# A change to a kernel

A Trainium2 kernel in raw Bass. Each change is traced through the code before it is run; then its result is given, and at the end why.

## The inputs

From the reference program:

~~~python
kernel_name = 'mk_flamingo_gated_d2_seqx_r8_696e46'
~~~

The reference program's inputs, by name, type and shape:

~~~text
x: float32 [4, 256, 256]
ctx_1024: float32 [4, 256, 128]
g_xattn: float32 [2]
g_ffn: float32 [2]
L0_xattn_Wq: float32 [128, 128]
L0_xattn_bq: float32 [128]
L0_xattn_Wk: float32 [128, 128]
L0_xattn_bk: float32 [128]
L0_ffn_w_gate_up: float32 [2048, 256]
L0_ffn_w_proj: float32 [256, 1024]
L1_xattn_in_proj_w: float32 [256, 128]
L1_xattn_conv_w: float32 [256, 4]
L1_xattn_conv_b: float32 [256]
L1_xattn_x_proj_w: float32 [40, 256]
L1_xattn_dt_proj_w: float32 [256, 8]
L1_xattn_dt_proj_b: float32 [256]
L1_xattn_A_log: float32 [256, 16]
L1_xattn_D: float32 [256]
L1_ffn_router_weight: float32 [256, 64]
L1_ffn_gate_proj: float32 [64, 256, 96]
L1_ffn_up_proj: float32 [64, 256, 96]
L1_ffn_down_proj: float32 [64, 96, 256]
~~~

## The kernel

This version passes the check below. Parts that the changes do not touch are left out, as marked.

~~~python
from contextlib import ExitStack
import numpy as np
import concourse.bass as bass
from concourse import mybir
ALU = mybir.AluOpType
ACT = mybir.ActivationFunctionType
AX = mybir.AxisListType
F32 = mybir.dt.float32
BF16 = mybir.dt.bfloat16
F16 = mybir.dt.float16
I32 = mybir.dt.int32
U32 = mybir.dt.uint32
P = 128
B, L, D, C = 4, 256, 256, 128
TOK = B * L
NT = TOK // P
H = 1024
HC = H // P
GROUP = 64
DI, DS, DR, DC = 256, 16, 8, 4
XD = DR + 2 * DS
E, I, TOPK, CAP = 64, 96, 8, 128
HI, LO = 16, 8
GE = 8
RING = 16
PRE = 16
NX = 8
LN_EPS = 1e-5
RMS_EPS = float(np.finfo(np.float32).eps)
NACC = 4
AROWS = TOK + P
XW = D + E
def part(ap, *dims, offset=0):
    return bass.AP(tensor=ap.tensor, offset=ap.offset + offset, ap=[list(ap.ap[0])] + [list(d) for d in dims])
class Semaphores:
    def __init__(self, sem):
# ... lines 37 to 49 left out
        self.st_bc = sem("st_bc")
        self.sp_l = sem("sp_l")
        self.delta_sb = sem("delta_sb")
# ... lines 53 to 59 left out
        self.m_y_ps = sem("m_y_ps")
        self.cb_out = sem("cb_out")
        self.st_out = sem("st_out")
        self.c_fix = sem("c_fix")
        self.c_ident = sem("c_ident")
        self.c_pad = sem("c_pad")
        self.ln_stats = sem("ln_stats")
        self.ln_v = sem("ln_v")
        self.ln_r = sem("ln_r")
        self.q_md = sem("q_md")
        self.q_sg = sem("q_sg")
        self.q_ms = sem("q_ms")
        self.attT_ps = sem("attT_ps")
        self.scan_ok = sem("scan_ok")
        self.y_ok = sem("y_ok")
        self.hsq_ok = sem("hsq_ok")
        self.acc_ok = sem("acc_ok")
        self.ss_sb = sem("ss_sb")
        self.coef_ok = sem("coef_ok")
        self.tab_ps = sem("tab_ps")
        self.m_idx = sem("m_idx")
        self.m_ye = sem("m_ye")
        self.idx_ok = sem("idx_ok")
        self.m_go = sem("m_go")
        self.ctxT_ps = sem("ctxT_ps")
        self.ctxT_sb = sem("ctxT_sb")
        self.wT_ps = sem("wT_ps")
        self.wT_sb = sem("wT_sb")
        self.tg_sb = sem("tg_sb")
        self.Aneg = sem("Aneg")
        self.xin_ps = sem("xin_ps")
        self.xin_sb = sem("xin_sb")
        self.q_cast = sem("q_cast")
        self.conv = sem("conv")
        self.u_sb = sem("u_sb")
        self.xn1T_ps = sem("xn1T_ps")
        self.xn1T_sb = sem("xn1T_sb")
        self.xd_ps = sem("xd_ps")
        self.dt_ps = sem("dt_ps")
        self.sp_abs = sem("sp_abs")
        self.sp_relu = sem("sp_relu")
        self.sp_exp = sem("sp_exp")
        self.sp_ln = sem("sp_ln")
        self.qk_ps = sem("qk_ps")
        self.qk_sb = sem("qk_sb")
        self.en_max = sem("en_max")
        self.att_exp = sem("att_exp")
        self.attT_sb = sem("attT_sb")
        self.quantT_ps = sem("quantT_ps")
        self.xn2T_ps = sem("xn2T_ps")
        self.q_done = sem("q_done")
        self.xs_hi = sem("xs_hi")
        self.xs_r = sem("xs_r")
        self.xs_mid = sem("xs_mid")
        self.dA_ok = sem("dA_ok")
# ... lines 115 to 120 left out
        self.xn4T_ps = sem("xn4T_ps")
        self.xn4T_sb = sem("xn4T_sb")
        self.r_sub = sem("r_sub")
        self.r_exp = sem("r_exp")
        self.m_hT = sem("m_hT")
        self.m_gu_ps = sem("m_gu_ps")
        self.m_sg = sem("m_sg")
        self.m_hT_ps = sem("m_hT_ps")
        self.en_ps = sem("en_ps")
        self.att_n = sem("att_n")
        self.xm_ps = sem("xm_ps")
        self.x1_sb = sem("x1_sb")
        self.xs_lo = sem("xs_lo")
        self.ss_ps = sem("ss_ps")
        self.y2_sb = sem("y2_sb")
        self.yT_ps = sem("yT_ps")
        self.y1_sb = sem("y1_sb")
        self.x3_sb = sem("x3_sb")
        self.lg_ps = sem("lg_ps")
        self.r_maskb = sem("r_maskb")
        self.pos_ps = sem("pos_ps")
        self.oh_ok = sem("oh_ok")
        self.diag_ok = sem("diag_ok")
        self.idx_ps = sem("idx_ps")
        self.idx_step = sem("idx_step")
        self.m_xT_ps = sem("m_xT_ps")
        self.m_xT = sem("m_xT")
        self.m_hh = sem("m_hh")
        self.q_scales = sem("q_scales")
        self.q_ndd = sem("q_ndd")
        self.q_rd = sem("q_rd")
        self.sp_c = sem("sp_c")
        self.du_sb = sem("du_sb")
        self.att_r = sem("att_r")
        self.hpart_ok = sem("hpart_ok")
        self.x2_sb = sem("x2_sb")
        self.r_soft = sem("r_soft")
        self.r_top = sem("r_top")
        self.r_rep = sem("r_rep")
        self.r_mask = sem("r_mask")
        self.r_topsum = sem("r_topsum")
        self.r_slot = sem("r_slot")
        self.cb_sum = sem("cb_sum")
def build(nc, x, ctx_in, g_xattn, g_ffn, Wq, bq, Wk, bk, w_gate_up, w_proj, in_proj_w, conv_w, conv_b,
          x_proj_w, dt_proj_w, dt_proj_b, A_log, D_skip, router_w, gate_proj, up_proj, down_proj, out):
    with ExitStack() as stack:
        def sb(name, shape, dt=F32):
            return stack.enter_context(nc.sbuf_tensor(name, shape, dt))
        def sem(name):
            return stack.enter_context(nc.semaphore(name))
        bank = [stack.enter_context(nc.psum_tensor(f"bank{i}", [P, 512], F32)) for i in range(8)]
        bc_rows = nc.dram_tensor("bc_rows", [XD, TOK], F32, kind="Internal").ap()
        routed = nc.dram_tensor("routed", [TOK, XW], F32, kind="Internal").ap()
        sums = nc.dram_tensor("sums", [NACC * AROWS, D], F32, kind="Internal").ap()
# ... lines 175 to 187 left out
        A_sb = sb("A_sb", [P, 2, DS])
        u = sb("u", [P, 2, TOK])
        xin = sb("xin", [P, 2, B, L + DC - 1])
        att = part(xin[:, 0, 0, 0:1], (L, NT), (1, L))
        delta = sb("delta", [P, 2, TOK])
        du = sb("du", [P, 2, TOK])
        bc_buf = sb("bc_buf", [P, 4, TOK])
        Bbc, Cbc = bc_buf[:, 0:2], bc_buf[:, 2:4]
# ... lines 196 to 206 left out
        ffn = sb("ffn", [P, 5, 512])
        hT, th_buf, hsq, acc_sq = ffn[:, 0], ffn[:, 1], ffn[:, 2], ffn[:, 3:5]
        xdbl = ffn[0:XD, 0:2].rearrange("p a b -> p (a b)")
        attT = ffn[:, 0:4].rearrange("p a (b m) -> p (a b) m", m=L)
        ARENA = RING * (2 * 2 * I + D)
# ... lines 212 to 215 left out
        NQ = 16 * D + 2 * H
        q_raw = arena[:, 0:NQ]
        q_abs = arena[:, NQ:NQ + NQ // 2].bitcast(BF16)
        q_sign = xs[:, :, :, :].rearrange("p a b c -> p (a b c)")
        q_r = arena[:, NQ // 2:NQ].bitcast(BF16)
        ssm_flat = ssm[:, :, :, :].rearrange("p a b c -> p (a b c)")
        q_nd = ssm_flat[:, 0:NQ // 2].bitcast(BF16)
        q_m = ssm_flat[:, NQ // 2:NQ].bitcast(BF16)
        NG = NQ // GROUP
        q_sum = sb("q_sum", [P, NG])
        q_scale = sb("q_scale", [P, 2, NG], BF16)
        stats = sb("stats", [P, NT, 6])
        mv = sb("mv", [P, NT, 2])
        ssum = sb("ssum", [P, NT])
        rstd = sb("rstd", [P, NT])
        nmax = sb("nmax", [P, NT])
        asum = sb("asum", [P, NT])
        rasum = sb("rasum", [P, NT])
        coef = sb("coef", [P, NT])
# ... lines 235 to 248 left out
        zero_f = sb("zero_f", [P, D])
        def grid(base, k, dt=F32):
            v = part(base, (1, NT * E), offset=k * NT * E)
            return (v if dt is F32 else v.bitcast(dt)).rearrange("p (j e) -> p j e", e=E)
# ... lines 253 to 269 left out
        xeT = part(ssm_flat, (D, 2), (1, D), offset=2560)
        sg = part(ssm_flat, (P, 2), (1, I), offset=3072)
        hh = part(ssm_flat, (P, 2), (1, I), offset=3584)
        hhT = part(ssm_flat, (P, 2), (1, P), offset=4096)
        ye = part(ssm_flat, (D, NX), (1, D), offset=4608)
        idx2 = sb("idx2", [P, NX, 2], I32)
        comb = part(arena[:, 0:1], (NACC * 2 * D, NT // 2), (2 * D, NACC), (1, 2 * D))
        csum = sb("csum", [P, 2, D])
        res = xnT[:, :, :].rearrange("p a (b d) -> p (a b) d", d=D)
        s = Semaphores(sem)
        ld_moe = [sem(f"ld_moe{k}") for k in range(2)]
        m_gather = [sem(f"m_gather{k}") for k in range(NX)]
        m_scatter = [sem(f"m_scatter{k}") for k in range(NX)]
        ld_comb = [sem(f"ld_comb{k}") for k in range(4)]
        block = stack.enter_context(nc.Block())
        ld_bc = [s.ld_bc0, s.ld_bc1]
        halves = range(2)
        xn = [xw[:, j, 0:D] for j in range(NT)]
        @block.sync
        def _(sp):
            sp.dma_start(ctx_sb[:, :, :], ctx_in.rearrange("b (h p) c -> p (b h) c", p=P)).then_inc(s.ld_ctx, 16)
            sp.dma_start(w_small[:, :, :], in_proj_w.rearrange("(h p) d -> p h d", p=P)).then_inc(s.ld_ssmw, 16)
# ... lines 292 to 305 left out
            sp.wait_ge(s.st_bc, 16)
            sp.wait_ge(s.sp_l, 2)
            sp.wait_ge(s.delta_sb, 2)
            def bc_load(n, b):
                for dst, row in ((Bbc, DR), (Cbc, DR + DS)):
                    src = bc_rows[row:row + 1, :]
                    src = bass.AP(tensor=src.tensor, offset=src.offset + n * TOK, ap=[[0, P], [1, TOK]])
                    sp.dma_start(dst[:, b, :], src).then_inc(ld_bc[b], 16)
            def moe_load(b, e):
                slot = e % RING
                for k, w in enumerate((gate_proj, up_proj)):
                    sp.dma_start(w_gu[:, k, bass.ds(slot, 2), :],
                                 w[bass.ds(e, 2)].rearrange("e (p t) i -> p e (t i)", t=2)).then_inc(ld_moe[b], 16)
                sp.dma_start(w_dn[:, bass.ds(slot, 2), :],
                             down_proj[bass.ds(e, 2)].rearrange("e i d -> i e d")).then_inc(ld_moe[b], 16)
            bc_load(0, 0)
            bc_load(1, 1)
            for th in halves:
                with sp.Fori(0, 4 if th == 0 else 3) as i:
                    for b in range(2):
                        if th == 0:
                            sp.wait_ge(s.quantT_sb, 6)
                            moe_load(b, i * 4 + 2 * b)
                        sp.wait_ge(s.dBu_ok, (i * 2 + (th * 8 + b + 1)) * 2)
                        sp.wait_ge(s.prod_ok, (i * 2 + (th * 8 + b + 2)) * 2)
                        bc_load(i * 2 + (th * 8 + b + 2), b)
            for k in range(2):
# ... lines 333 to 360 left out
        def _(pool):
# ... lines 362 to 376 left out
            pool.iota(row_of[:, :], [[1, NT]], base=1, channel_multiplier=NT, allow_small_or_imprecise_dtypes=True).then_inc(s.c_ident, 1)
            pool.memset(tok_i[:, E:E + NX], 0).then_inc(s.c_ident, 1)
            pool.memset(zero_f[:, :], 0.0).then_inc(s.c_misc, 1)
            def ln_rstd(n):
                pool.wait_ge(s.ln_stats, 16 * n)
                pool.tensor_single_scalar(rstd[:, :], mv[:, :, 1], LN_EPS, op=ALU.add).then_inc(s.ln_v, 1)
                pool.wait_ge(s.ln_v, n)
                pool.tensor_tensor(rstd[:, :], rstd[:, :], mhalf[:, :], ALU.pow).then_inc(s.ln_r, 1)
            ln_rstd(1)
            pool.wait_ge(s.q_md, 1)
            pool.wait_ge(s.q_sg, 1)
            pool.tensor_tensor(q_sign, q_sign, q_m, ALU.mult).then_inc(s.q_ms, 1)
            ln_rstd(2)
            pool.wait_ge(s.attT_ps, B)
            for h in halves:
                pool.memset(hc_prod[:, h, :], 0.0).then_inc(s.prod_ok, 1)
            for th in halves:
                with pool.Fori(0, 4) as i:
                    for b in range(2):
                        step = i * 2 + (th * 8 + b)
                        pool.wait_ge(ld_bc[b], (i * 32) + (th * 4 + 1) * 32)
                        for h in halves:
                            pool.wait_ge(s.scan_ok, step * 2 + (h + 3))
                            pool.wait_ge(s.y_ok, step * 2 + (h + 1))
                            pool.tensor_tensor(hc_prod[:, h, :], hs[:, h, :], Cbc[:, b, :], ALU.mult).then_inc(s.prod_ok, 1)
                        pool.wait_ge(s.hsq_ok, step + 2)
                        pool.wait_ge(s.acc_ok, step + 2)
                        pool.tensor_tensor(acc_sq[:, th, :], acc_sq[:, th, :], hsq, ALU.add).then_inc(s.acc_ok, 1)
            pool.wait_ge(s.ss_sb, 1)
            pool.tensor_tensor(coef[:, :], ssum[:, :], mhalf[:, :], ALU.pow).then_inc(s.coef_ok, 1)
# ... lines 407 to 409 left out
            pool.wait_ge(s.tab_ps, GE)
            def gather(k):
                pool.wait_ge(s.ld_routed, 16)
                pool.indirect_dma_start(out=xe[:, k, :], out_offset=None, in_=routed,
                                        in_offset=bass.IndirectOffsetOnAxis(ap=idx2[:, k, 0:1], axis=0)).then_inc(m_gather[k], 16)
# ... lines 415 to 417 left out
            pool.wait_ge(s.zfill, 16)
            def pool_experts(i):
                for k in range(NX):
                    pool.wait_ge(s.m_ye, i * NX + (k + 2))
# ... lines 422 to 427 left out
                    pool.indirect_dma_start(out=sums, out_offset=bass.IndirectOffsetOnAxis(ap=idx2[:, k, 1:2], axis=0),
                                            in_=ye[:, k, :], in_offset=None, compute_op=ALU.add).then_inc(m_scatter[k], 16)
                    pool.wait_ge(s.m_idx, i * NX + (NX + k + 1))
                    pool.sem_inc(s.m_go, 1)
# ... lines 432 to 439 left out
        def _(act):
            act.dma_start(xp_sb, x_proj_w).then_inc(s.ld_ssmw, 16)
            act.dma_start(dtw_sb, dt_proj_w.rearrange("(h p) r -> p h r", p=P)).then_inc(s.ld_ssmw, 16)
            act.dma_start(conv_sb[:, :, :], conv_w.rearrange("(h p) k -> p h k", p=P)).then_inc(s.ld_cols, 16)
            act.dma_start(A_sb[:, :, :], A_log.rearrange("(h p) n -> p h n", p=P)).then_inc(s.ld_cols, 16)
            for k, v in enumerate((conv_b, dt_proj_b, D_skip)):
                act.dma_start(vec_rows[2 * k:2 * k + 2, :], v.rearrange("(h p) -> h p", p=P)).then_inc(s.ld_ssmw, 16)
# ... lines 447 to 450 left out
            NCOLS = 16 * 4
            for b in range(2):
                act.wait_ge(s.ctxT_ps, b + 1)
                act.activation(ctxT[:, b * 512:(b + 1) * 512], bank[b][:, :], ACT.Copy).then_inc(s.ctxT_sb, 1)
            act.wait_ge(s.wT_ps, 1)
            act.activation(inprojT[:, :], bank[2][:, 0:DI], ACT.Copy).then_inc(s.wT_sb, 1)
            act.activation(xprojT[:, :, :], part(bank[2][:, 0:1], (XD, 2), (1, XD), offset=DI), ACT.Copy).then_inc(s.wT_sb, 1)
            act.wait_ge(s.wT_ps, 2)
            act.activation(dtT[:, :], bank[3][0:DR, 0:DI], ACT.Copy).then_inc(s.wT_sb, 1)
            act.activation(cols[:, :], bank[3][:, DI:DI + 8], ACT.Copy).then_inc(s.wT_sb, 1)
            act.wait_ge(s.wT_ps, 3)
            act.activation(wqkT[:, :, :], part(bank[4][:, 0:1], (C, 2), (1, C)), ACT.Copy).then_inc(s.wT_sb, 1)
            act.wait_ge(s.ld_cols, NCOLS)
            act.activation(tg[:, :], gates[:, :], ACT.Tanh).then_inc(s.tg_sb, 1)
            act.activation(A_sb[:, :, :], A_sb[:, :, :], ACT.Exp).then_inc(s.Aneg, 1)
            act.wait_ge(s.c_pad, 1)
            for k in range(4):
                act.wait_ge(s.xin_ps, k + 1)
                act.activation(xin[:, k // 2, 2 * (k % 2):2 * (k % 2) + 2, DC - 1:], bank[(5, 6, 7, 0)[k]][:, :].rearrange("p (b l) -> p b l", l=L),
                               ACT.Copy).then_inc(s.xin_sb, 1)
            act.wait_ge(s.ld_quant, 16)
            act.wait_ge(s.ld_quant2, 16)
            act.activation(q_abs, q_raw, ACT.Abs).then_inc(s.q_cast, 1)
            act.activation(q_sign, q_raw, ACT.Sign).then_inc(s.q_sg, 1)
            for h in halves:
                act.wait_ge(s.conv, 4 * h + 4)
                act.activation(u[:, h, :], u[:, h, :], ACT.Silu).then_inc(s.u_sb, 1)
            for k in range(4):
                act.wait_ge(s.xn1T_ps, k + 1)
                act.activation(xnT[:, k // 2, (k % 2) * 512:(k % 2) * 512 + 512], bank[1 + k][:, :], ACT.Copy).then_inc(s.xn1T_sb, 1)
            for c in range(2):
                act.wait_ge(s.xd_ps, c + 1)
                act.activation(xdbl[:, c * 512:(c + 1) * 512], bank[5 + c][0:XD, :], ACT.Copy).then_inc(s.xd_sb, 1)
            for k in range(4):
                h, c = k // 2, k % 2
                act.wait_ge(s.dt_ps, k + 1)
                src = bank[(7, 0, 1, 2)[k]][:, :]
                act.activation(delta[:, h, c * 512:c * 512 + 512], src, ACT.Abs, bias=cols[:, 2 + h:3 + h]).then_inc(s.sp_abs, 1)
                act.activation(du[:, h, c * 512:c * 512 + 512], src, ACT.Relu, bias=cols[:, 2 + h:3 + h]).then_inc(s.sp_relu, 1)
            for h in halves:
                act.wait_ge(s.sp_abs, 2 * h + 2)
                act.activation(delta[:, h, :], delta[:, h, :], ACT.Exp, scale=-1.0).then_inc(s.sp_exp, 1)
            for h in halves:
                act.wait_ge(s.sp_exp, h + 1)
                act.activation(Cbc[:, h, :], delta[:, h, :], ACT.Ln, bias=1.0).then_inc(s.sp_ln, 1)
            for k in range(4):
                act.wait_ge(s.qk_ps, k + 1)
                act.activation((qT, kT)[k // 2][:, (k % 2) * 512:(k % 2) * 512 + 512], bank[3 + k][:, :], ACT.Identity,
                               bias=cols[:, 6 + k // 2:7 + k // 2]).then_inc(s.qk_sb, 1)
            for j in range(NT):
                act.wait_ge(s.en_max, 2 * (j // 2) + 2)
                act.activation(att[:, j, :], bank[(7, 0, 1, 2)[j // 2]][:, (j % 2) * L:(j % 2) * L + L], ACT.Exp, bias=nmax[:, j:j + 1],
                               accum_out=asum[:, j:j + 1]).then_inc(s.att_exp, 1)
            for b in range(B):
                act.wait_ge(s.attT_ps, b + 1)
                act.wait_ge(s.st_bc, 16)
                act.activation(attT[:, 2 * b:2 * b + 2, :], bank[3 + b][:, :].rearrange("p (a m) -> p a m", m=L), ACT.Copy).then_inc(s.attT_sb, 1)
            for k in range(6):
                act.wait_ge(s.quantT_ps, k + 1)
                src = bank[3 + k % 4][:, :].bitcast(BF16).rearrange("p (a m) -> p a m", m=P)
                if k < 4:
                    dst = part(wguT[:, 0, 0:1], (2 * H, 2), (P, 4), (1, P), offset=k * 4 * P)
                    act.activation(dst, src.rearrange("p (k a) m -> p k a m", k=2), ACT.Copy).then_inc(s.quantT_sb, 1)
                else:
                    act.activation(wpT[:, :, (k - 4) * P:(k - 4) * P + P], src, ACT.Copy).then_inc(s.quantT_sb, 1)
            for k in range(4):
                kc, c = k // 2, slice((k % 2) * 512, (k % 2) * 512 + 512)
                act.wait_ge(s.xn2T_ps, k + 1)
                act.wait_ge(s.q_done, 1)
                act.activation(xs[:, 0, kc, c], bank[(7, 0, 1, 2)[k]][:, :], ACT.Copy).then_inc(s.xs_hi, 1)
            for k in range(4):
                kc, c = k // 2, slice((k % 2) * 512, (k % 2) * 512 + 512)
                act.wait_ge(s.xs_r, k + 1)
                act.activation(xs[:, 1, kc, c], xnT[:, kc, c], ACT.Copy).then_inc(s.xs_mid, 1)
            act.sem_inc(s.hsq_ok, 1)
            act.wait_ge(s.Aneg, 2)
            act.wait_ge(s.delta_sb, 2)
            for th in halves:
                with act.Fori(0, 4) as i:
                    for b in range(2):
                        step = i * 2 + (th * 8 + b)
                        for h in halves:
                            act.wait_ge(s.scan_ok, step * 2 + (h + 1))
                            act.activation(part(dA[:, h, 0:1], (L, B), (1, L - 1), offset=1), part(delta[:, h, 0:1], (L, B), (1, L - 1), offset=1),
                                           ACT.Exp, scale=A_sb[:, h, bass.ds(step, 1)]).then_inc(s.dA_ok, 1)
                            if h == 0:
                                act.wait_ge(s.gu_ps, step + 1)
                                act.activation(th_buf, bank[7][:, :], ACT.Tanh, scale=0.5).then_inc(s.tanh_ok, 1)
                        act.wait_ge(s.h_ok, step + 2)
                        act.wait_ge(s.acc_ok, step + 2)
                        act.activation(hsq, hT, ACT.Square).then_inc(s.hsq_ok, 1)
                for k in range(2):
                    act.wait_ge(s.proj_ok, 8 * th + 9)
                    act.activation(xw[:, 4 * th + 2 * k:4 * th + 2 * k + 2, 0:D], bank[1 + k][:, :].rearrange("p (a m) -> p a m", m=D), ACT.Copy).then_inc(s.po_copy, 1)
            for h in halves:
                act.wait_ge(s.xn_sb, 3 * NT)
                act.activation(xnT[:, h, :].rearrange("p (b l) -> p b l", l=L), part(xw[:, 0, 0:1], (2 * XW, B), (1, L), offset=h * XW), ACT.Silu).then_inc(s.z_sb, 1)
            for k in range(4):
                act.wait_ge(s.xn4T_ps, k + 1)
                act.activation(xnT[:, k // 2, (k % 2) * 512:(k % 2) * 512 + 512], bank[1 + k][:, :], ACT.Copy).then_inc(s.xn4T_sb, 1)
            act.wait_ge(s.r_sub, 1)
            act.activation(prob[:, :, :], prob[:, :, :], ACT.Exp).then_inc(s.r_exp, 1)
            act.wait_ge(s.tab_ps, GE)
            act.sem_inc(s.m_hT, 1)
            act.sem_inc(s.m_ye, 1)
            def act_experts(i):
                for k in range(NX):
                    e = i * NX + k
                    act.wait_ge(s.m_gu_ps, e + 1)
                    act.activation(sg[:, k % 2, :], bank[2 + k % 2][:, 0:I], ACT.Silu).then_inc(s.m_sg, 1)
                    if not (isinstance(i, int) and i == 0 and k == 0):
                        act_result(i, (k - 1) % NX, e)
                    act.wait_ge(s.m_hT_ps, e + 2)
                    act.activation(hhT[0:I, k % 2, :], bank[4 + k % 2][0:I, 0:P], ACT.Copy).then_inc(s.m_hT, 1)
            def act_result(i, k, n):
                act.wait_ge(s.m_y_ps, n)
                act.wait_ge(s.idx_ok, n)
                act.activation(ye[:, k, :], bank[6 + k % 2][:, 0:D], ACT.Copy).then_inc(s.m_ye, 1)
            act_experts(0)
            with act.Fori(1, E // NX) as i:
                act_experts(i)
            act_result(0, NX - 1, E)
        @block.tensor
        def _(pe):
            pe.wait_ge(s.c_ident, 1)
            pe.wait_ge(s.ld_ctx, 16)
# ... lines 577 to 599 left out
            def transpose_tokens(n, banks, done):
                for kc in range(2):
                    for c in range(2):
                        for j in range(4):
                            pe.wait_ge(s.xn_sb, NT * (n - 1) + 4 * c + j + 1)
                            ins = pe.transpose(bank[banks[2 * kc + c]][:, j * P:j * P + P], xw[:, 4 * c + j, kc * P:kc * P + P], ident[:, :])
                        ins.then_inc(done, 1)
# ... lines 607 to 668 left out
            def state_sum(step):
                for h in halves:
                    pe.wait_ge(s.prod_ok, step * 2 + (h + 1))
                    for c in range(2):
                        ins = pe.matmul(bank[3 + 2 * h + c][:, :], ident[:, :], hc_prod[:, h, c * 512:c * 512 + 512],
                                        start=False, stop=False, skip_group_check=True)
                    ins.then_inc(s.y_ok, 1)
# ... lines 676 to 740 left out
            pe.sem_inc(s.m_hT_ps, 1)
            def turn_input(k, e):
                pe.wait_ge(m_gather[k], e)
                for t in range(2):
                    ins = pe.transpose(bank[k % 2][:, t * P:t * P + P], part(xe[:, k, 0:1], (2, P), offset=t), ident[:, :])
                ins.then_inc(s.m_xT_ps, 1)
            def down(k, slot, e):
                pe.wait_ge(s.m_hT, e + 2)
                pe.wait_ge(s.m_ye, e + 1)
                pe.matmul(bank[6 + k % 2][:, 0:D], hhT[0:I, k % 2, :], w_dn[:, bass.ds(slot, 1), :], start=True, stop=True).then_inc(s.m_y_ps, 1)
            def pe_experts(i):
                for k in range(NX):
                    if k % 2 == 0:
# ... lines 754 to 774 left out
        def _(dve):
            def layer_norm(n, ready):
                for j in range(NT):
                    ready(j)
                    dve.bn_stats(stats[:, j, :], x_res[:, j, :]).then_inc(s.ln_stats, 1)
                for j in range(NT):
                    dve.wait_ge(s.ln_stats, 16 * (n - 1) + j + 1)
                    ins = dve.bn_aggr(mv[:, j, :], stats[:, j, :])
                    ins.then_inc(s.ln_stats, 1)
                dve.wait_ge(s.ln_r, n)
                for j in range(NT):
                    dve.tensor_scalar(xn[j], x_res[:, j, :], mv[:, j, 0:1], rstd[:, j:j + 1], ALU.subtract, ALU.mult).then_inc(s.xn_sb, 1)
            dve.wait_ge(s.ld_x, 16)
            layer_norm(1, lambda j: None)
            dve.wait_ge(s.ld_cols, 16 * 4)
            dve.wait_ge(s.wT_sb, 4)
            for h in halves:
                dve.wait_ge(s.xin_sb, 2 * h + 2)
                ub = u[:, h, :].rearrange("p (b l) -> p b l", l=L)
                for k in range(DC):
                    src = xin[:, h, :, k:k + L]
                    if k == 0:
                        dve.tensor_scalar(ub, src, conv_sb[:, h, 0:1], cols[:, h:h + 1], ALU.mult, ALU.add).then_inc(s.conv, 1)
                    else:
                        dve.wait_ge(s.conv, 4 * h + k)
                        dve.scalar_tensor_tensor(out=ub, in0=src, scalar=conv_sb[:, h, k:k + 1], in1=ub, op0=ALU.mult, op1=ALU.add).then_inc(s.conv, 1)
            dve.wait_ge(s.Aneg, 1)
            dve.tensor_scalar(A_sb[:, :, :], A_sb[:, :, :], -1.0, None, ALU.mult).then_inc(s.Aneg, 1)
            qg = q_abs.rearrange("p (g n) -> p g n", n=GROUP)
            dve.wait_ge(s.q_cast, 1)
            dve.tensor_reduce(q_sum[:, :], qg, AX.X, ALU.add).then_inc(s.q_scales, 1)
            dve.wait_ge(s.q_scales, 1)
            dve.tensor_scalar(q_scale[:, 0, :], q_sum[:, :], 1.0 / GROUP, 1e-8, ALU.mult, ALU.max).then_inc(s.q_scales, 1)
            dve.wait_ge(s.q_scales, 2)
            dve.tensor_scalar(q_scale[:, 1, :], q_scale[:, 0, :], 0.5, None, ALU.mult).then_inc(s.q_scales, 1)
            def over_group(k):
                return part(q_scale[:, k, 0:1], (1, NG), (0, GROUP))
            ndg, mg = (t.rearrange("p (g n) -> p g n", n=GROUP) for t in (q_nd, q_m))
            dve.tensor_tensor(ndg, qg, over_group(0), ALU.subtract).then_inc(s.q_ndd, 1)
            dve.wait_ge(s.q_scales, 3)
            dve.tensor_tensor(mg, qg, over_group(1), ALU.is_gt).then_inc(s.q_md, 1)
            dve.wait_ge(s.q_ndd, 1)
            dve.wait_ge(s.q_sg, 1)
            dve.tensor_tensor(q_r, q_abs, q_nd, ALU.subtract).then_inc(s.q_rd, 1)
            for h in halves:
                dve.wait_ge(s.sp_exp, h + 1)
                dve.tensor_scalar(Bbc[:, h, :], delta[:, h, :], 1.0, None, ALU.add).then_inc(s.sp_c, 1)
                dve.wait_ge(s.sp_c, 2 * h + 1)
                dve.scalar_tensor_tensor(out=Bbc[:, h, :], in0=Bbc[:, h, :], scalar=-1.0, in1=delta[:, h, :], op0=ALU.add, op1=ALU.subtract).then_inc(s.sp_c, 1)
                dve.wait_ge(s.sp_c, 2 * h + 2)
                dve.wait_ge(s.sp_ln, h + 1)
                dve.tensor_tensor(Cbc[:, h, :], Cbc[:, h, :], Bbc[:, h, :], ALU.subtract).then_inc(s.sp_l, 1)
                dve.wait_ge(s.sp_l, h + 1)
                dve.tensor_tensor(delta[:, h, :], Cbc[:, h, :], du[:, h, :], ALU.add).then_inc(s.delta_sb, 1)
                dve.wait_ge(s.delta_sb, h + 1)
                dve.tensor_tensor(du[:, h, :], delta[:, h, :], u[:, h, :], ALU.mult).then_inc(s.du_sb, 1)
            for j in range(NT):
                dve.wait_ge(s.en_ps, 2 * (j // 2) + 2)
                dve.tensor_reduce(nmax[:, j:j + 1], bank[(7, 0, 1, 2)[j // 2]][:, (j % 2) * L:(j % 2) * L + L], AX.X, ALU.max, negate=True).then_inc(s.en_max, 1)
            for j in range(NT):
                dve.wait_ge(s.att_exp, j + 1)
                dve.reciprocal(rasum[:, j:j + 1], asum[:, j:j + 1]).then_inc(s.att_r, 1)
                dve.wait_ge(s.att_r, j + 1)
                dve.tensor_scalar(att[:, j, :], att[:, j, :], rasum[:, j:j + 1], None, ALU.mult).then_inc(s.att_n, 1)
            dve.wait_ge(s.q_ms, 1)
            dve.wait_ge(s.q_rd, 1)
            dve.tensor_tensor(q_r, q_r, q_sign, ALU.mult).then_inc(s.q_done, 1)
            dve.wait_ge(s.tg_sb, 1)
            for j in range(NT):
                dve.wait_ge(s.xm_ps, 2 * (j // 2) + 2)
                dve.scalar_tensor_tensor(out=x_res[:, j, :], in0=bank[(7, 0, 1, 2)[j // 2]][:, (j % 2) * L:(j % 2) * L + L], scalar=tg[:, 0:1],
                                         in1=x_res[:, j, :], op0=ALU.mult, op1=ALU.add).then_inc(s.x1_sb, 1)
            layer_norm(2, lambda j: dve.wait_ge(s.x1_sb, j + 1))
            for k in range(4):
                kc, c = k // 2, slice((k % 2) * 512, (k % 2) * 512 + 512)
                dve.wait_ge(s.xs_hi, k + 1)
                dve.tensor_tensor(xnT[:, kc, c], bank[(7, 0, 1, 2)[k]][:, :], xs[:, 0, kc, c], ALU.subtract).then_inc(s.xs_r, 1)
            for k in range(4):
                kc, c = k // 2, slice((k % 2) * 512, (k % 2) * 512 + 512)
                dve.wait_ge(s.xs_mid, k + 1)
                dve.tensor_tensor(xs[:, 2, kc, c], xnT[:, kc, c], xs[:, 1, kc, c], ALU.subtract).then_inc(s.xs_lo, 1)
            dve.sem_inc(s.h_ok, 1)
            dve.wait_ge(s.q_done, 1)
            for h in halves:
                dve.memset(part(dA[:, h, 0:1], (L, B), (1, 1)), 0.0).then_inc(s.scan_ok, 1)
            for th in halves:
                dve.memset(acc_sq[:, th, :], 0.0).then_inc(s.acc_ok, 1)
            for th in halves:
                with dve.Fori(0, 4) as i:
                    for b in range(2):
                        step = i * 2 + (th * 8 + b)
                        dve.wait_ge(ld_bc[b], (i * 32) + (th * 4 + 1) * 32)
                        for h in halves:
                            dve.wait_ge(s.scan_ok, step * 2 + (h + 1))
                            dve.tensor_tensor(dBu[:, h, :], du[:, h, :], Bbc[:, b, :], ALU.mult).then_inc(s.dBu_ok, 1)
                        for h in halves:
                            dve.wait_ge(s.dBu_ok, step * 2 + (h + 1))
                            dve.wait_ge(s.dA_ok, step * 2 + (h + 1))
                            dve.wait_ge(s.prod_ok, step * 2 + (h + 1))
                            dve.tensor_tensor_scan(hs[:, h, :], dA[:, h, :], dBu[:, h, :], 0.0, ALU.mult, ALU.add).then_inc(s.scan_ok, 1)
                            if h == 0:
                                dve.wait_ge(s.tanh_ok, step + 1)
                                dve.scalar_tensor_tensor(out=th_buf, in0=th_buf, scalar=1.0, in1=bank[7][:, :], op0=ALU.add, op1=ALU.mult).then_inc(s.hpart_ok, 1)
                                dve.wait_ge(s.hpart_ok, step + 1)
                                dve.wait_ge(s.hsq_ok, step + 1)
                                dve.wait_ge(s.proj_ok, step + 1)
                                dve.tensor_tensor(hT, th_buf, bank[0][:, :], ALU.mult).then_inc(s.h_ok, 1)
            dve.wait_ge(s.ss_ps, 1)
            dve.tensor_scalar(ssum[:, :], bank[7][:, 0:NT], 1.0 / (4 * H), RMS_EPS, ALU.mult, ALU.add).then_inc(s.ss_sb, 1)
            dve.wait_ge(s.coef_ok, 1)
            dve.tensor_scalar(coef[:, :], coef[:, :], 0.5, tg[:, 2:3], ALU.mult, ALU.mult).then_inc(s.coef_ok, 1)
            dve.wait_ge(s.coef_ok, 2)
            dve.wait_ge(s.po_copy, 4)
            for j in range(NT):
                dve.scalar_tensor_tensor(out=x_res[:, j, :], in0=xn[j], scalar=coef[:, j:j + 1], in1=x_res[:, j, :], op0=ALU.mult, op1=ALU.add).then_inc(s.x2_sb, 1)
            layer_norm(3, lambda j: dve.wait_ge(s.x2_sb, j + 1))
            dve.wait_ge(s.y_ok, 34)
# ... lines 892 to 900 left out
            for j in range(NT):
                dve.wait_ge(s.yT_ps, j // 2 + 1)
                dve.scalar_tensor_tensor(out=x_res[:, j, :], in0=bank[(7, 0, 1, 2)[j // 2]][:, (j % 2) * D:(j % 2) * D + D], scalar=tg[:, 1:2],
                                         in1=x_res[:, j, :], op0=ALU.mult, op1=ALU.add).then_inc(s.x3_sb, 1)
            layer_norm(4, lambda j: dve.wait_ge(s.x3_sb, j + 1))
            dve.wait_ge(s.lg_ps, 1)
            lg = bank[5][:, :].rearrange("p (j e) -> p j e", e=E)
            dve.tensor_reduce(nmax[:, :], lg, AX.X, ALU.max).then_inc(s.r_soft, 1)
            dve.wait_ge(s.r_soft, 1)
            dve.tensor_tensor(prob[:, :, :], lg, part(nmax[:, :], (1, NT), (0, E)), ALU.subtract).then_inc(s.r_sub, 1)
            dve.wait_ge(s.r_exp, 1)
            dve.tensor_reduce(asum[:, :], prob[:, :, :], AX.X, ALU.add).then_inc(s.r_soft, 1)
            dve.wait_ge(s.r_soft, 2)
            dve.reciprocal(rasum[:, :], asum[:, :]).then_inc(s.r_soft, 1)
            dve.wait_ge(s.r_soft, 3)
            dve.tensor_tensor(prob[:, :, :], prob[:, :, :], part(rasum[:, :], (1, NT), (0, E)), ALU.mult).then_inc(s.r_soft, 1)
            dve.wait_ge(s.r_soft, 4)
            for j in range(NT):
# ... lines 919 to 925 left out
            dve.wait_ge(s.r_mask, 1)
            dve.tensor_reduce(asum[:, :], top8[:, :, :], AX.X, ALU.add).then_inc(s.r_topsum, 1)
            dve.wait_ge(s.r_topsum, 1)
            dve.reciprocal(rasum[:, :], asum[:, :]).then_inc(s.r_topsum, 1)
            dve.wait_ge(s.r_topsum, 2)
            for j in range(NT):
                dve.scalar_tensor_tensor(out=xw[:, j, D:XW], in0=prob[:, j, :], scalar=rasum[:, j:j + 1], in1=mask[:, j, :], op0=ALU.mult, op1=ALU.mult).then_inc(s.r_w, 1)
            dve.wait_ge(s.pos_ps, 1)
            dve.tensor_scalar(pos[:, :, :], mask[:, :, :], -4096.0, 4096.0, ALU.mult, ALU.add).then_inc(s.r_slot, 1)
            dve.wait_ge(s.r_slot, 1)
            dve.tensor_tensor(pos_i[:, :, :], pos[:, :, :], bank[6][:, :].rearrange("p (j e) -> p j e", e=E), ALU.add).then_inc(s.r_slot, 1)
            dve.wait_ge(s.r_slot, 2)
            dve.tensor_scalar(hi_i[:, :, :], pos_i[:, :, :], 3, None, ALU.logical_shift_right).then_inc(s.r_slot, 1)
            dve.wait_ge(s.r_slot, 3)
            dve.tensor_copy(hi_lo[:, 0, :], hi_i[:, :, :].rearrange("p j e -> p (j e)")).then_inc(s.r_slot, 1)
            dve.tensor_scalar(pos_i[:, :, :], pos_i[:, :, :], LO - 1, None, ALU.bitwise_and).then_inc(s.r_slot, 1)
            dve.wait_ge(s.r_slot, 5)
            dve.tensor_copy(hi_lo[:, 1, :], pos_i[:, :, :].rearrange("p j e -> p (j e)")).then_inc(s.r_slot, 1)
# ... lines 944 to 949 left out
            for l in range(LO):
                for j in range(NT):
                    dve.tensor_scalar(oh_lo[:, l, j, :], hi_lo[:, 1, j * E:(j + 1) * E], float(l), row_of[:, j:j + 1],
                                      ALU.is_equal, ALU.mult).then_inc(s.oh_ok, 1)
            dve.tensor_reduce(d_e[:, :], ident[:, :].rearrange("p (a b) -> p b a", b=GE), AX.X, ALU.add).then_inc(s.diag_ok, 1)
            dve.tensor_reduce(d_hi[:, :], ident[:, :].rearrange("p (a b) -> p a b", b=GE), AX.X, ALU.add).then_inc(s.diag_ok, 1)
            dve.wait_ge(s.diag_ok, 2)
# ... lines 957 to 979 left out
            def take_input(k, e):
                dve.wait_ge(s.m_xT_ps, e + 1)
                dve.tensor_copy(xeT[:, k % 2, :], bank[k % 2][:, 0:D]).then_inc(s.m_xT, 1)
# ... lines 983 to 1006 left out
_INS = ["x", "ctx_1024", "g_xattn", "g_ffn", "L0_xattn_Wq", "L0_xattn_bq", "L0_xattn_Wk", "L0_xattn_bk", "L0_ffn_w_gate_up",
# ... lines 1008 to 1010 left out
def kernel(**inputs):
# ... lines 1012 to 1015 left out
    for name in _INS:
        a = np.ascontiguousarray(inputs[name])
        arrays[f"in_{name}"] = a
        args.append(nc.dram_tensor(f"in_{name}", a.shape, mybir.dt.from_np(a.dtype), kind="ExternalInput").ap())
    args.append(nc.dram_tensor("out_x", (B, L, D), F32, kind="ExternalOutput").ap())
# ... lines 1021 to 1024 left out
~~~

## The check

Each version is built for the chip and then run in the instruction-level simulator with its race detector on. The run must end, and the outputs must be finite and agree with the reference within bounds. A version can fail by a data race, a semaphore race, a deadlock, NaN or inf, wrong values, a read of memory that it has not written, or a refusal by the build. The simulator fills memory that was never written with NaN and refuses most reads of bytes that still belong to an earlier tile.

## Change 1, to the kernel above

~~~diff
--- before.py
+++ after.py
@@ -66,14 +66,19 @@
         self.ln_stats = sem("ln_stats")
         self.ln_v = sem("ln_v")
         self.ln_r = sem("ln_r")
-        self.q_md = sem("q_md")
-        self.q_sg = sem("q_sg")
-        self.q_ms = sem("q_ms")
+        self.q_cast = sem("q_cast")
+        self.q_scales = sem("q_scales")
+        self.q_ndd = sem("q_ndd")
+        self.acc_ok = sem("acc_ok")
+        self.sp_c = sem("sp_c")
+        self.sp_ln = sem("sp_ln")
+        self.sp_relu = sem("sp_relu")
+        self.u_sb = sem("u_sb")
+        self.du_sb = sem("du_sb")
         self.attT_ps = sem("attT_ps")
         self.scan_ok = sem("scan_ok")
         self.y_ok = sem("y_ok")
         self.hsq_ok = sem("hsq_ok")
-        self.acc_ok = sem("acc_ok")
         self.ss_sb = sem("ss_sb")
         self.coef_ok = sem("coef_ok")
         self.tab_ps = sem("tab_ps")
@@ -89,19 +94,18 @@
         self.Aneg = sem("Aneg")
         self.xin_ps = sem("xin_ps")
         self.xin_sb = sem("xin_sb")
-        self.q_cast = sem("q_cast")
         self.conv = sem("conv")
-        self.u_sb = sem("u_sb")
         self.xn1T_ps = sem("xn1T_ps")
         self.xn1T_sb = sem("xn1T_sb")
         self.xd_ps = sem("xd_ps")
         self.dt_ps = sem("dt_ps")
         self.sp_abs = sem("sp_abs")
-        self.sp_relu = sem("sp_relu")
         self.sp_exp = sem("sp_exp")
-        self.sp_ln = sem("sp_ln")
+        self.q_sg = sem("q_sg")
         self.qk_ps = sem("qk_ps")
         self.qk_sb = sem("qk_sb")
+        self.att_r = sem("att_r")
+        self.att_n = sem("att_n")
         self.en_max = sem("en_max")
         self.att_exp = sem("att_exp")
         self.attT_sb = sem("attT_sb")
@@ -127,7 +131,6 @@
         self.m_sg = sem("m_sg")
         self.m_hT_ps = sem("m_hT_ps")
         self.en_ps = sem("en_ps")
-        self.att_n = sem("att_n")
         self.xm_ps = sem("xm_ps")
         self.x1_sb = sem("x1_sb")
         self.xs_lo = sem("xs_lo")
@@ -146,12 +149,9 @@
         self.m_xT_ps = sem("m_xT_ps")
         self.m_xT = sem("m_xT")
         self.m_hh = sem("m_hh")
-        self.q_scales = sem("q_scales")
-        self.q_ndd = sem("q_ndd")
+        self.q_md = sem("q_md")
         self.q_rd = sem("q_rd")
-        self.sp_c = sem("sp_c")
-        self.du_sb = sem("du_sb")
-        self.att_r = sem("att_r")
+        self.q_ms = sem("q_ms")
         self.hpart_ok = sem("hpart_ok")
         self.x2_sb = sem("x2_sb")
         self.r_soft = sem("r_soft")
@@ -222,6 +222,7 @@
         q_nd = ssm_flat[:, 0:NQ // 2].bitcast(BF16)
         q_m = ssm_flat[:, NQ // 2:NQ].bitcast(BF16)
         NG = NQ // GROUP
+        qg = q_abs.rearrange("p (g n) -> p g n", n=GROUP)
         q_sum = sb("q_sum", [P, NG])
         q_scale = sb("q_scale", [P, 2, NG], BF16)
         stats = sb("stats", [P, NT, 6])
@@ -276,6 +277,8 @@
         comb = part(arena[:, 0:1], (NACC * 2 * D, NT // 2), (2 * D, NACC), (1, 2 * D))
         csum = sb("csum", [P, 2, D])
         res = xnT[:, :, :].rearrange("p a (b d) -> p (a b) d", d=D)
+        def over_group(k):
+            return part(q_scale[:, k, 0:1], (1, NG), (0, GROUP))
         s = Semaphores(sem)
         ld_moe = [sem(f"ld_moe{k}") for k in range(2)]
         m_gather = [sem(f"m_gather{k}") for k in range(NX)]
@@ -383,9 +386,21 @@
                 pool.wait_ge(s.ln_v, n)
                 pool.tensor_tensor(rstd[:, :], rstd[:, :], mhalf[:, :], ALU.pow).then_inc(s.ln_r, 1)
             ln_rstd(1)
-            pool.wait_ge(s.q_md, 1)
-            pool.wait_ge(s.q_sg, 1)
-            pool.tensor_tensor(q_sign, q_sign, q_m, ALU.mult).then_inc(s.q_ms, 1)
+            pool.wait_ge(s.q_cast, 1)
+            pool.wait_ge(s.q_scales, 2)
+            pool.tensor_tensor(q_nd.rearrange("p (g n) -> p g n", n=GROUP), qg, over_group(0), ALU.subtract).then_inc(s.q_ndd, 1)
+            for th in halves:
+                pool.memset(acc_sq[:, th, :], 0.0).then_inc(s.acc_ok, 1)
+            for h in halves:
+                pool.wait_ge(s.sp_c, 2 * h + 2)
+                pool.wait_ge(s.sp_ln, h + 1)
+                pool.tensor_tensor(Cbc[:, h, :], Cbc[:, h, :], Bbc[:, h, :], ALU.subtract).then_inc(s.sp_l, 1)
+                pool.wait_ge(s.sp_l, h + 1)
+                pool.wait_ge(s.sp_relu, 2 * h + 2)
+                pool.tensor_tensor(delta[:, h, :], Cbc[:, h, :], du[:, h, :], ALU.add).then_inc(s.delta_sb, 1)
+                pool.wait_ge(s.delta_sb, h + 1)
+                pool.wait_ge(s.u_sb, h + 1)
+                pool.tensor_tensor(du[:, h, :], delta[:, h, :], u[:, h, :], ALU.mult).then_inc(s.du_sb, 1)
             ln_rstd(2)
             pool.wait_ge(s.attT_ps, B)
             for h in halves:
@@ -463,6 +478,8 @@
             act.wait_ge(s.ld_cols, NCOLS)
             act.activation(tg[:, :], gates[:, :], ACT.Tanh).then_inc(s.tg_sb, 1)
             act.activation(A_sb[:, :, :], A_sb[:, :, :], ACT.Exp).then_inc(s.Aneg, 1)
+            act.wait_ge(s.Aneg, 1)
+            act.activation(A_sb[:, :, :], A_sb[:, :, :], ACT.Copy, scale=-1.0).then_inc(s.Aneg, 1)
             act.wait_ge(s.c_pad, 1)
             for k in range(4):
                 act.wait_ge(s.xin_ps, k + 1)
@@ -471,7 +488,6 @@
             act.wait_ge(s.ld_quant, 16)
             act.wait_ge(s.ld_quant2, 16)
             act.activation(q_abs, q_raw, ACT.Abs).then_inc(s.q_cast, 1)
-            act.activation(q_sign, q_raw, ACT.Sign).then_inc(s.q_sg, 1)
             for h in halves:
                 act.wait_ge(s.conv, 4 * h + 4)
                 act.activation(u[:, h, :], u[:, h, :], ACT.Silu).then_inc(s.u_sb, 1)
@@ -493,14 +509,22 @@
             for h in halves:
                 act.wait_ge(s.sp_exp, h + 1)
                 act.activation(Cbc[:, h, :], delta[:, h, :], ACT.Ln, bias=1.0).then_inc(s.sp_ln, 1)
+            act.activation(q_sign, q_raw, ACT.Sign).then_inc(s.q_sg, 1)
             for k in range(4):
                 act.wait_ge(s.qk_ps, k + 1)
                 act.activation((qT, kT)[k // 2][:, (k % 2) * 512:(k % 2) * 512 + 512], bank[3 + k][:, :], ACT.Identity,
                                bias=cols[:, 6 + k // 2:7 + k // 2]).then_inc(s.qk_sb, 1)
+            def attention_rows(j):
+                act.wait_ge(s.att_r, j + 1)
+                act.activation(att[:, j, :], att[:, j, :], ACT.Copy, scale=rasum[:, j:j + 1]).then_inc(s.att_n, 1)
             for j in range(NT):
                 act.wait_ge(s.en_max, 2 * (j // 2) + 2)
                 act.activation(att[:, j, :], bank[(7, 0, 1, 2)[j // 2]][:, (j % 2) * L:(j % 2) * L + L], ACT.Exp, bias=nmax[:, j:j + 1],
                                accum_out=asum[:, j:j + 1]).then_inc(s.att_exp, 1)
+                if j >= 2:
+                    attention_rows(j - 2)
+            attention_rows(NT - 2)
+            attention_rows(NT - 1)
             for b in range(B):
                 act.wait_ge(s.attT_ps, b + 1)
                 act.wait_ge(s.st_bc, 16)
@@ -798,47 +822,33 @@
                     else:
                         dve.wait_ge(s.conv, 4 * h + k)
                         dve.scalar_tensor_tensor(out=ub, in0=src, scalar=conv_sb[:, h, k:k + 1], in1=ub, op0=ALU.mult, op1=ALU.add).then_inc(s.conv, 1)
-            dve.wait_ge(s.Aneg, 1)
-            dve.tensor_scalar(A_sb[:, :, :], A_sb[:, :, :], -1.0, None, ALU.mult).then_inc(s.Aneg, 1)
-            qg = q_abs.rearrange("p (g n) -> p g n", n=GROUP)
             dve.wait_ge(s.q_cast, 1)
             dve.tensor_reduce(q_sum[:, :], qg, AX.X, ALU.add).then_inc(s.q_scales, 1)
             dve.wait_ge(s.q_scales, 1)
             dve.tensor_scalar(q_scale[:, 0, :], q_sum[:, :], 1.0 / GROUP, 1e-8, ALU.mult, ALU.max).then_inc(s.q_scales, 1)
             dve.wait_ge(s.q_scales, 2)
             dve.tensor_scalar(q_scale[:, 1, :], q_scale[:, 0, :], 0.5, None, ALU.mult).then_inc(s.q_scales, 1)
-            def over_group(k):
-                return part(q_scale[:, k, 0:1], (1, NG), (0, GROUP))
-            ndg, mg = (t.rearrange("p (g n) -> p g n", n=GROUP) for t in (q_nd, q_m))
-            dve.tensor_tensor(ndg, qg, over_group(0), ALU.subtract).then_inc(s.q_ndd, 1)
             dve.wait_ge(s.q_scales, 3)
-            dve.tensor_tensor(mg, qg, over_group(1), ALU.is_gt).then_inc(s.q_md, 1)
-            dve.wait_ge(s.q_ndd, 1)
-            dve.wait_ge(s.q_sg, 1)
-            dve.tensor_tensor(q_r, q_abs, q_nd, ALU.subtract).then_inc(s.q_rd, 1)
+            dve.tensor_tensor(q_m.rearrange("p (g n) -> p g n", n=GROUP), qg, over_group(1), ALU.is_gt).then_inc(s.q_md, 1)
             for h in halves:
                 dve.wait_ge(s.sp_exp, h + 1)
                 dve.tensor_scalar(Bbc[:, h, :], delta[:, h, :], 1.0, None, ALU.add).then_inc(s.sp_c, 1)
                 dve.wait_ge(s.sp_c, 2 * h + 1)
                 dve.scalar_tensor_tensor(out=Bbc[:, h, :], in0=Bbc[:, h, :], scalar=-1.0, in1=delta[:, h, :], op0=ALU.add, op1=ALU.subtract).then_inc(s.sp_c, 1)
-                dve.wait_ge(s.sp_c, 2 * h + 2)
-                dve.wait_ge(s.sp_ln, h + 1)
-                dve.tensor_tensor(Cbc[:, h, :], Cbc[:, h, :], Bbc[:, h, :], ALU.subtract).then_inc(s.sp_l, 1)
-                dve.wait_ge(s.sp_l, h + 1)
-                dve.tensor_tensor(delta[:, h, :], Cbc[:, h, :], du[:, h, :], ALU.add).then_inc(s.delta_sb, 1)
-                dve.wait_ge(s.delta_sb, h + 1)
-                dve.tensor_tensor(du[:, h, :], delta[:, h, :], u[:, h, :], ALU.mult).then_inc(s.du_sb, 1)
-            for j in range(NT):
-                dve.wait_ge(s.en_ps, 2 * (j // 2) + 2)
-                dve.tensor_reduce(nmax[:, j:j + 1], bank[(7, 0, 1, 2)[j // 2]][:, (j % 2) * L:(j % 2) * L + L], AX.X, ALU.max, negate=True).then_inc(s.en_max, 1)
-            for j in range(NT):
-                dve.wait_ge(s.att_exp, j + 1)
-                dve.reciprocal(rasum[:, j:j + 1], asum[:, j:j + 1]).then_inc(s.att_r, 1)
-                dve.wait_ge(s.att_r, j + 1)
-                dve.tensor_scalar(att[:, j, :], att[:, j, :], rasum[:, j:j + 1], None, ALU.mult).then_inc(s.att_n, 1)
+            dve.wait_ge(s.q_ndd, 1)
+            dve.wait_ge(s.q_sg, 1)
+            dve.tensor_tensor(q_r, q_abs, q_nd, ALU.subtract).then_inc(s.q_rd, 1)
+            dve.wait_ge(s.q_md, 1)
+            dve.tensor_tensor(q_sign, q_sign, q_m, ALU.mult).then_inc(s.q_ms, 1)
             dve.wait_ge(s.q_ms, 1)
             dve.wait_ge(s.q_rd, 1)
             dve.tensor_tensor(q_r, q_r, q_sign, ALU.mult).then_inc(s.q_done, 1)
+            for j in range(NT):
+                dve.wait_ge(s.en_ps, 2 * (j // 2) + 2)
+                dve.tensor_reduce(nmax[:, j:j + 1], bank[(7, 0, 1, 2)[j // 2]][:, (j % 2) * L:(j % 2) * L + L], AX.X, ALU.max, negate=True).then_inc(s.en_max, 1)
+            for j in range(NT):
+                dve.wait_ge(s.att_exp, j + 1)
+                dve.reciprocal(rasum[:, j:j + 1], asum[:, j:j + 1]).then_inc(s.att_r, 1)
             dve.wait_ge(s.tg_sb, 1)
             for j in range(NT):
                 dve.wait_ge(s.xm_ps, 2 * (j // 2) + 2)
@@ -857,8 +867,7 @@
             dve.wait_ge(s.q_done, 1)
             for h in halves:
                 dve.memset(part(dA[:, h, 0:1], (L, B), (1, 1)), 0.0).then_inc(s.scan_ok, 1)
-            for th in halves:
-                dve.memset(acc_sq[:, th, :], 0.0).then_inc(s.acc_ok, 1)
+            dve.wait_ge(s.du_sb, 2)
             for th in halves:
                 with dve.Fori(0, 4) as i:
                     for b in range(2):
~~~

### Trace

1. The hunks, in order.
 - `Semaphores`: declarations reordered; no name added or lost.
 - `qg` and `over_group` move to build level.
 - Pool: the q_sign product goes. Added are `q_nd`, two memsets of `acc_sq[:, th, :]` (acc_ok), and the softplus tail writing Cbc, delta and du (sp_l, delta_sb, du_sb).
 - ACT: gains the A_sb negation (Aneg). Sign moves after the Ln loop (q_sg). `attention_rows` scales att (att_n).
 - DVE: loses the A_sb negation, q_nd, the softplus tail, the att scaling and the acc_sq memsets. It gains the q_sign product (q_ms). The q_r product moves before nmax, and `dve.wait_ge(s.du_sb, 2)` is added.

2. Aneg. ACT does Exp, `act.wait_ge(s.Aneg, 1)`, then Copy with scale -1.0, reaching 2. Its own later `act.wait_ge(s.Aneg, 2)` still guards the dA use. Both increments are on ACT and the second waits for the first, so the read after write is ordered.

3. Pool `q_nd`. Does it read q_scale half 0 after it is written? DVE raises q_scales 1 (sum), 2 (half 0), 3 (half 1), each gated on the last; `pool.wait_ge(s.q_scales, 2)` means half 0 is written. q_abs is covered by q_cast 1. DVE reads q_nd after `dve.wait_ge(s.q_ndd, 1)`. Operands are in SBUF, so Pool may use them.

4. Sign moved later. q_r is `arena[:, NQ // 2:NQ]`, the upper half of q_raw, which Sign reads. Could q_r overwrite it first? `dve.wait_ge(s.q_sg, 1)` still stands before the q_r subtraction. q_sign times q_m waits q_md 1 and follows the same q_sg wait. q_done follows q_ms and q_rd. Does Sign wait on anything DVE does after that wait? Sign follows Abs, Silu, dt_ps, Exp and Ln; none of these wait on q_r or later. The printed lines show no cycle there.

5. Softplus tail on Pool, h=0: waits sp_c 2 (Bbc final) and sp_ln 1 (Cbc written and delta read by ACT); sp_l goes to 1. Then sp_relu 2 covers both du chunks, and delta is written. DVE's reads of delta ended before sp_c 2. u_sb 1 covers u. h=1: sp_c 4, sp_ln 2, sp_l 2, sp_relu 4, delta_sb 2, u_sb 2, du_sb 2. SP waits sp_l 2 and delta_sb 2 before bc_load overwrites bc_buf. ACT waits delta_sb 2 before dA. DVE's dBu reads du after du_sb 2. Closed.

6. att on ACT. Exp j raises att_exp to j+1; DVE waits it, takes the reciprocal and raises att_r to j+1. `attention_rows(j)` waits att_r j+1, which also orders the in-place att[:, j] rewrite behind Exp j. Trips: j=2 calls row 0, j=5 row 3, j=7 row 5; rows 6 and 7 follow the loop. DVE's reciprocals start after all eight nmax, whose en_ps values come from PE in partly left-out lines. Row 0 on ACT needs no later Exp. att_n still ends at 8.

7. acc_ok. Pool now gives increments 1 and 2 and all later ones. At step 0 ACT and Pool ask for 2, at step 8 for 10, at step 15 for 17. One engine makes every increment, so no count is borrowed from another engine. The count is sound; whether the bytes are still zero when step 0 reads them is a separate question.

8. Which bytes are `acc_sq`? `hT, th_buf, hsq, acc_sq = ffn[:, 0], ffn[:, 1], ffn[:, 2], ffn[:, 3:5]`, so `acc_sq[:, 0]` is ffn row 3, 512 floats. `attT = ffn[:, 0:4].rearrange("p a (b m) -> p (a b) m", m=L)` holds eight blocks of 256 floats; blocks 6 and 7 are ffn row 3. ACT writes `attT[:, 2 * b:2 * b + 2, :]`: at b=0 row 0, at b=2 row 2, at b=3 blocks 6 and 7, exactly the bytes of `acc_sq[:, 0, :]`. `acc_sq[:, 1]` is row 4 and is not touched by attT.

9. Order in the earlier version: DVE cleared acc_sq after xs_lo, behind x1_sb and xm_ps, hence after attention had consumed attT. Now Pool clears it right after q_ndd, with no wait of its own in between.

10. Is the Pool memset ordered with ACT's b=3 write? That write waits `s.attT_ps` 4 and `s.st_bc` 16. attT_ps comes from PE transposing att, which depends on att_n (ACT), on att_r (DVE), and on DVE's earlier program. The only Pool signal DVE meets there is q_ndd 1, incremented by the instruction before the memset. A q_ndd increment does not say that the memset after it has completed. acc_ok, the memsets' own semaphore, is waited on by ACT only in the Fori loop, after the attT writes.

11. Can Pool's later signals carry that order? sp_l and delta_sb are awaited by SP before bc_load, after st_bc; ACT's first printed wait on delta_sb is after attT, and DVE's first on du_sb is before the scan loop. ln_r 2 comes after `ln_rstd(2)`, whose stats need x1_sb, after the attention product. In the other direction Pool waits attT_ps B only after the memsets. So the printed lines order neither side. PE's lines 607 to 668 are left out; a wait there on Pool's later semaphores cannot be ruled out, but nothing printed calls for one, since banks 7, 0, 1 and 2 are freed by sp_abs and sp_relu on ACT.

12. Values even when the memset comes first: ACT overwrites row 3 with attention weights of the last batch, and nothing clears it again. Pool's first add, `acc_sq[:, 0] += hsq`, then starts from these weights, adding a positive amount to the sums of squares of the first 512 tokens. These feed ssum and coef. A softmax row sums to about 1 over 256 keys, so the excess per token is of order 1; whether that passes the bound depends on the size of hT. If the memset came late instead, it would erase weights PE still needs.

13. Remaining places. `dA` column memsets still follow q_done. hsq_ok and h_ok are unchanged. The Copy activation with a [P,1] scale fits the operand forms the Trainium skill's ScalarE page gives, which allow per-partition scale operands.

14. Weighing. The semaphore counts and the moved arithmetic hold up. The fault is the hoisted clear of `acc_sq[:, 0]`, which shares ffn row 3 with attT blocks 6 and 7. The two writes, from Pool and ACT, have no ordering path in the printed code, so the race detector is expected to report them first. Should an unseen PE wait order them, the accumulator would still start from attention weights, giving finite wrong sums. The forecast is a data race, with wrong values as the alternative.

Verdict before the run: it fails with a data race (chance of passing: 4 in 100).

### Result

The version failed with a data race.

~~~text
RaceCondition: Single-core race (core 0)
WRITE(ffn) without proper synchronization with prior op WRITE(ffn) which is Pool instruction #23, but this WRITE is only synchronized with Pool instructions through #22.
Prior Instruction I-379 :  PL Memset out=[dt.float32@ffn_set+1536:[[2560, 128], [1, 512]]] mode=Const constant=0  update:S[acc_ok]++1
Current Instruction I-974 : ACT Activation wait:S[st_bc]>=16 out=[dt.float32@ffn_set+1536:[[2560, 128], [1, 512]]] in=[dt.float32@bank6_set:[[512, 128], [1, 512]], 0, 1, 0] func=ActivationFunctionType.Copy  update:S[attT_sb]++1
~~~

## Trying a fix

Steps 8 to 11 found this fault: I-379, the Pool memset #23, clears ffn+1536, `acc_sq[:, 0]`; I-974 writes attT there, synchronized only through Pool #22, the q_nd subtraction. A repair must clear after PE's last attT read, which `ln_rstd(2)` already awaits through xm_ps, x1_sb and ln_stats.

~~~diff
--- before.py
+++ after.py
@@ -390,6 +390,4 @@
             pool.wait_ge(s.q_scales, 2)
             pool.tensor_tensor(q_nd.rearrange("p (g n) -> p g n", n=GROUP), qg, over_group(0), ALU.subtract).then_inc(s.q_ndd, 1)
-            for th in halves:
-                pool.memset(acc_sq[:, th, :], 0.0).then_inc(s.acc_ok, 1)
             for h in halves:
                 pool.wait_ge(s.sp_c, 2 * h + 2)
@@ -403,4 +401,6 @@
                 pool.tensor_tensor(du[:, h, :], delta[:, h, :], u[:, h, :], ALU.mult).then_inc(s.du_sb, 1)
             ln_rstd(2)
+            for th in halves:
+                pool.memset(acc_sq[:, th, :], 0.0).then_inc(s.acc_ok, 1)
             pool.wait_ge(s.attT_ps, B)
             for h in halves:
~~~

Pool's wait for ln_stats 32 follows every x1_sb and hence xm_ps 8, so the attT writes and their reads likely end before the clear; the xm_ps increments are in left-out lines. The memsets stay on Pool and acc_ok still counts 2 before step 0. No cycle arises, since layer norm 2 needs no acc_ok. The remaining risk is a second fault behind the first, in left-out waits or aliases touched by the other moves. Chance of passing: 88 in 100.

The patched version passed the check.

The run confirms that the clear behind `ln_rstd(2)` passes the check; the patched version was not run on a chip. The patch cures the fault by ordering the clear after attention. The patch takes xm_ps to follow PE's last attT read, which rests on left-out PE lines. "A repair must clear after PE's last attT read" holds only while `acc_sq` shares bytes with `attT`; separate bytes for `acc_sq` would also remove the overlap. Given up is the clear's early place beside attention; the change's other moves stay, and no run tested them singly.

## Why change 1 failed

The rule, from the message, is that two writes to the same bytes by different engines need a synchronizing path between them. Before the change, DVE's program order put the clear after its waits on `xm_ps`, `x1_sb` and `xs_mid`, behind the attention products. By the code a chip would be harmed too: with the memset first, weights stay in the accumulator; with it last, weights may be erased before PE reads them. The size of the error is not run.

The trace in hindsight. Steps 8 to 11 decided it: row 3 is shared, and only signals from before the memset reach ACT. The message confirms the pair.

Step 10 has one false claim: "The only Pool signal DVE meets there is q_ndd 1". DVE's earlier program also has `dve.wait_ge(s.ln_r, n)` with n = 1. It precedes the memset in Pool's order, so the finding stands.

Step 11 left open a wait in the left-out PE lines; "synchronized with Pool instructions through #22" settles that doubt. Step 12's second fault, weights left in the accumulator, was not run by itself; the patched version lacks it, since its clear follows the second layer norm's statistics, which DVE takes after `x1_sb`.

To carry over. When a clear of an accumulator moves, check which other views share its bytes, and whether a wait ahead of it in program order puts the new place after the last use of those views before the accumulation.
